# A change to a kernel

A Trainium2 kernel in raw Bass. Each change is traced through the code before it is run; then its result is given, and at the end why.

## The inputs

From the reference program:

~~~python
kernel_name = 'mk_seq_postln_d2_jaxref_r8_347a53'
~~~

The reference program's inputs, by name, type and shape:

~~~text
L0_attn_x: float32 [16, 256, 128]
L0_attn_ln1_g: float32 [128]
L0_attn_ln1_b: float32 [128]
L0_attn_w_qkv: float32 [128, 384]
L0_attn_b_qkv: float32 [384]
L0_attn_w_out: float32 [128, 128]
L0_attn_b_out: float32 [128]
L0_attn_ln2_g: float32 [128]
L0_attn_ln2_b: float32 [128]
L0_attn_w1: float32 [128, 512]
L0_attn_b1: float32 [512]
L0_attn_w2: float32 [512, 128]
L0_attn_b2: float32 [128]
L0_ffn_gate_weight: float32 [8, 128]
L0_ffn_w1: float32 [8, 512, 128]
L0_ffn_b1: float32 [8, 512]
L0_ffn_w2: float32 [8, 128, 512]
L0_ffn_b2: float32 [8, 128]
L1_attn_Wq: float32 [128, 128]
L1_attn_Wk: float32 [128, 128]
L1_attn_Wv: float32 [128, 128]
L1_attn_Wo: float32 [128, 128]
L1_attn_bo: float32 [128]
L1_ffn_gate_w: float32 [128, 8]
L1_ffn_w1: float32 [8, 128, 512]
L1_ffn_b1: float32 [8, 512]
L1_ffn_w2: float32 [8, 512, 128]
L1_ffn_b2: float32 [8, 128]
~~~

## The kernel

This version passes the check below. Parts that the changes do not touch are left out, as marked.

~~~python
import concourse.bass as bass
from concourse import mybir
from contextlib import ExitStack
P = 128
NB, TB, C = 16, 256, 128
T = NB * TB
NT = T // P
H, HD = 16, 8
BK = 64
E, F = 8, 512
FB = F // P
CT = 512
NC_ = T // CT
EPS = 1e-5
NEG = -1e30
KEEP_FROM = 4 * 128 * 6
ROW = C + 6
ROWS_OF = T
BLANKS = 9
NROWS = BLANKS * NC_ * 4 * P
BLANK = 131360.0
BLOCK = 2 * P
NBLK = (2 * T + E * (BLOCK - 1)) // BLOCK
WS = 64.0
XIN = 6
RING = 6
SENT = 4
ALU = mybir.AluOpType
ACT = mybir.ActivationFunctionType
AX = mybir.AxisListType
# ... lines 31 to 38 left out
    def __init__(self, eng, sem, per, b):
        self.eng, self.sem, self.per, self.b, self.n = eng, sem, per, b, 0
    def inc(self, ins):
        ins.then_inc(self.sem, 1)
        self.n += 1
    def wait(self):
        self.eng.wait_ge(self.sem, self.b * self.per + self.n)
    def link(self, ins):
        self.inc(ins)
        self.wait()
class Turn:
    def __init__(self, i, off):
        self.n, self.p, self.half = i * 2 + off, off % 2, i + off // 2
        self.first = isinstance(i, int) and i * 2 + off < 1
        self.early = isinstance(i, int) and i * 2 + off < 2
def wait(eng, sem, value):
    if isinstance(value, int) and value <= 0:
        return
    eng.wait_ge(sem, value)
def settle(eng, passed):
    eng.sem_inc(passed, 1)
class Mem:
    def __init__(self, nc, ctx, tag):
        self.nc, self.ctx, self.tag, self.sems = nc, ctx, tag, []
        ctx.callback(self.clear)
    def clear(self):
        if self.sems:
            self.nc.clear_and_free_semaphores(self.sems)
            self.nc.all_engine_barrier()
    def sb(self, name, shape, dt=F32):
        return self.ctx.enter_context(self.nc.sbuf_tensor(f"{self.tag}__{name}", shape, dt))
    def ps(self, name, shape, dt=F32):
        return self.ctx.enter_context(self.nc.psum_tensor(f"{self.tag}__{name}", shape, dt))
    def sem(self, name):
        self.sems.append(self.nc.alloc_semaphore(f"{self.tag}__{name}"))
        return self.sems[-1]
PACKS = {
# ... lines 76 to 85 left out
def numbers(shape):
    n = 1
    for v in shape:
        n *= v
    return n
# ... lines 91 to 94 left out
    for part, shape in parts:
# ... lines 96 to 113 left out
def parts_0(step):
    for s in range(NB + STAGES_0 - 1):
        for part in PARTS_0:
            for what, stage, k in part:
                if what == "lift":
                    if s > 0:
                        step(what, s - 1, k)
                elif 0 <= s - stage < NB:
                    step(what, s - stage, k)
def attention_0(nc, d, keep):
    with ExitStack() as ctx:
# ... lines 125 to 129 left out
        ident, ident16, identb, causal = keep["ident"], f16["ident16"], bf16["identb"], bf16["causal"]
# ... lines 131 to 152 left out
        S = m.ps("S", [P, 2, 512])
        ST = m.ps("ST", [P, 2, 512])
        OT = m.ps("OT", [P, 512])
        MI = m.ps("MI", [P, 512])
        WA = m.ps("WA", [P, 512])
        WB = m.ps("WB", [P, 512])
        MT = MI[:, 0:256].bitcast(F16).rearrange("p (a b) -> p a b", a=4)
        loaded = m.sem("loaded")
        cleared = m.sem("cleared")
        x_first, x_rest = m.sem("x_first"), m.sem("x_rest")
        xb_done = m.sem("xb_done")
        ln = m.sem("ln")
        var_done = m.sem("var_done")
        rstd_done = m.sem("rstd_done")
        pool_ln = m.sem("pool_ln")
        passed_pool, passed_dve = m.sem("passed_pool"), m.sem("passed_dve")
# ... lines 169 to 189 left out
        LOADS = 10
        def rows_landed(eng, n):
            eng.wait_ge(x_first if n < 2 else x_rest, 16)
        g1, s1 = cols[:, 0:1], cols[:, 1:2]
        scale = float(HD) ** -0.5
        block = ctx.enter_context(nc.Block())
        @block.sync
        def _(sp):
            sp.dma_start(x[:, 0:4, :], d["x"][:, 0:4, :]).then_inc(x_first, 16)
            for dst, src in ((a32[:], d["a32"]), (ident[:], d["ident"]), (a16[:], d["a16"]), (abf[:], d["abf"]),
                             (bo[:], d["b_out"].to_broadcast([P, C])), (bv[:], d["b_v"]),
                             (ks[0][:, :, 0:BK], d["kpad"]), (ks[1][:, :, 0:BK], d["kpad"]),
                             (ks[2][:, :, 0:BK], d["kpad"]),
                             (keep["gate0"][:], d["gate0"])):
                sp.dma_start(dst, src).then_inc(loaded, 16)
            sp.dma_start(x[:, 4:NT, :], d["x"][:, 4:NT, :]).then_inc(x_rest, 16)
        @block.gpsimd
        def _(pool):
# ... lines 208 to 215 left out
            pool.wait_ge(cleared, 4)
            pool.wait_ge(loaded, 16 * LOADS)
            def step(what, n, k):
                if what == "stats":
# ... lines 220 to 222 left out
                    t.link(pool.tensor_scalar(rstd[:], mv[:, :, 1], EPS, 1.0, ALU.add, ALU.mult))
                    pool.tensor_tensor(rstd[:], rstd[:], half[:], ALU.pow).then_inc(rstd_done, 1)
                if what == "norm":
                    rows_landed(pool, n)
                    for a in range(2):
                        ins = pool.tensor_tensor(keep["xs"][:, 2 * n + a, :], x[:, 2 * n + a, :], bo[:], ALU.add)
                    ins.then_inc(xb_done, 1)
                if what == "weights":
                    for u in (2 * k, 2 * k + 1):
# ... lines 232 to 239 left out
        def _(act):
            act.wait_ge(loaded, 16 * LOADS)
            act.wait_ge(cleared, 4)
            def step(what, n, k):
# ... lines 244 to 278 left out
        def _(dve):
            dve.wait_ge(loaded, 16 * LOADS)
            dve.wait_ge(cleared, 4)
            def step(what, n, k):
                if what == "stats":
                    rows_landed(dve, n)
                    wait(dve, rstd_done, n)
                    t = Tally(dve, ln, 3, n)
                    for a in range(2):
# ... lines 288 to 292 left out
                if what == "norm":
                    wait(dve, lift_full, n)
                    dve.wait_ge(rstd_done, n + 1)
                    dve.tensor_scalar(hn[:, 0, :], x[:, 2 * n, :], mv[:, 0, 0:1], rstd[:, 0:1],
                                      ALU.subtract, ALU.mult)
# ... lines 298 to 341 left out
                if what == "output":
                    dve.wait_ge(out_full, n + 1)
                    dve.wait_ge(xb_done, n + 1)
                    t = Tally(dve, x1_own, 1, n)
                    x1, xs = keep["x1"][:, 2 * n:2 * n + 2, :], keep["xs"][:, 2 * n:2 * n + 2, :]
# ... lines 347 to 351 left out
        def _(pe):
            pe.wait_ge(loaded, 16 * LOADS)
            pe.wait_ge(cleared, 4)
            def mi_taken(shifts, backs):
                wait(pe, mt_free, shifts)
                wait(pe, back_free, backs)
            def step(what, n, k):
# ... lines 359 to 375 left out
                if what == "proj":
                    pe.wait_ge(low_done, n + 1)
                    if k == 1:
                        wait(pe, va_done, n)
                        wait(pe, x1_done, n - 3)
                    wait(pe, proj_free, n * 4 + k - 1 if k > 1 else 0)
                    for a in range(2):
                        dst, g, w = (WA, WB)[k % 2][:, a * TB:(a + 1) * TB], 2 * (k % 2) + a, k // 2
# ... lines 384 to 454 left out
M_JOBS = NC_
PAIRS_0 = NC_ * E
JOBS = M_JOBS + PAIRS_0
COUNT_0 = M_JOBS + 2
ROUNDS = 15
FOLD_0 = COUNT_0 + ROUNDS + 6
SPARE = 6
G_RING = 8
BEGIN, END = -4, JOBS + 3
def job(s):
    return ("m", s, 0) if s < M_JOBS else ("e", (s - M_JOBS) // E, (s - M_JOBS) % E)
def is_pair(s):
    return M_JOBS <= s < JOBS
def kept_raw(s):
    return is_pair(s) and s + 1 < FOLD_0
def raw_pair(s):
    i = s - FOLD_0
    return M_JOBS + i if i >= 0 and kept_raw(M_JOBS + i) else None
def folds_0():
    out = []
    for s in range(FOLD_0, JOBS + 1):
        out += [(s, s - 1)]
        if raw_pair(s) is not None:
            out += [(s, raw_pair(s))]
    return out
def places_0():
    order = [j for _, j in folds_0()]
    chunk = lambda j: job(j)[1]
    place = {j: k for k, j in enumerate(order)}
    opens = {j for k, j in enumerate(order) if all(chunk(i) != chunk(j) for i in order[:k])}
    closes = {j: s for k, (s, j) in enumerate(folds_0()) if all(chunk(i) != chunk(j) for i in order[k + 1:])}
    ended = {s + 1: chunk(j) for j, s in closes.items()}
    return place, opens, set(closes), ended
# ... lines 488 to 504 left out
def dense_0(nc, d, keep, gates, rows):
    with ExitStack() as ctx:
        m = Mem(nc, ctx, "d")
        d32, f32 = unpacked(m, "d32")
        b1, cols, b2, bitf = f32["b1"], f32["cols"], f32["b2"], f32["bitf"]
# ... lines 510 to 532 left out
        G = m.sb("G", [P, G_RING, CT])
        blank = m.sb("blank", [P, 1, ROW])
        blanks = rows.rearrange("(i p r) c -> p i r c", p=P, r=4)
        N = NT * E
        L = keep["logits"][:].rearrange("p a e -> p (a e)")
# ... lines 538 to 548 left out
        add = m.sb("add", [P, 1], U32)
# ... lines 550 to 552 left out
        HB = m.ps("HB", [P, 4, CT])
        YB = m.ps("YB", [P, 2, CT])
        PB = m.ps("PB", [P, CT])
        QB = m.ps("QB", [P, CT])
# ... lines 557 to 568 left out
        xa, xs, x1, ident = keep["xa"], keep["xs"], keep["x1"], keep["ident"]
        def toks(c):
            return slice(c * CT, (c + 1) * CT)
        def tiles(c):
            return slice(4 * c, 4 * c + 4)
        def weights_of(s):
            kind, _, e = job(s)
            return E if kind == "m" else e
        def raw(s):
            i = s - M_JOBS
            if i < SPARE:
                return spare[:, i]
            i -= SPARE
            v = (x1 if i < NC_ else xs)[:, tiles(i % NC_), :]
            return v.rearrange("p a c -> p (a c)")
        def left_full(eng, *use):
            eng.wait_ge(s_["pb_full"], left[use] + 1)
        def right_full(eng, *use):
            eng.wait_ge(s_["qb_full"], right[use] + 1)
        block = ctx.enter_context(nc.Block())
        @block.sync
        def _(sp):
            sp.dma_start(d32[:], d["d32"]).then_inc(s_["loaded"], 16)
            for j in range(E + 1):
                wait(sp, s_["w_done"], j - 1)
# ... lines 594 to 597 left out
            for i in range(BLANKS * NC_):
                if i % 4 == 0:
                    sp.wait_ge(s_["counted"], min(i // 4 + 1, ROUNDS + 2))
                sp.dma_start(blanks[:, i], blank[:].to_broadcast([P, 4, ROW])).then_inc(s_["blanked"], 16)
            sp.wait_ge(s_["gt_done"], 1)
            cells = gates.rearrange("e (t j) -> (e t) j", j=P).rearrange("(a p) j -> p a j", p=P)
            sp.dma_start(cells, gT[:]).then_inc(s_["sent"], 16)
# ... lines 605 to 612 left out
        def _(pool):
# ... lines 614 to 617 left out
            for s in range(BEGIN, END):
# ... lines 619 to 622 left out
                if 0 <= s - 1 < M_JOBS or s in ended:
# ... lines 624 to 626 left out
                    t.link(pool.tensor_scalar(rstd[:], mv[:, :, 1], EPS, 1.0, ALU.add, ALU.mult))
                    pool.tensor_tensor(rstd[:], rstd[:], half[:], ALU.pow).then_inc(s_["rstd_done"], 1)
                    done += 1
                c = s + 4
# ... lines 631 to 641 left out
        def _(act):
            act.wait_ge(s_["loaded"], 16)
            def hidden(j):
                kind, _, e = job(j)
                gelu = ACT.Gelu if kind == "m" else ACT.Gelu_apprx_tanh
                q = j % 2
                for f in range(FB):
                    act.wait_ge(s_["h_full"], 4 * j + f + 1)
                    wait(act, s_["lo%d_done" % (f // 2)], j - 1)
                    at = weights_of(j) * FB + f
                    act.activation(hf[:, q, f], HB[:, f], gelu, scale=1.0 / WS,
                                   bias=b1[:, at:at + 1]).then_inc(s_["h_free"], 1)
                    if f % 2:
                        act.wait_ge(s_["h_free"], 4 * j + f + 1)
                        wait(act, s_["y_full"], j - 1)
                        act.activation(hh[:, q, f - 1:f + 1], hf[:, q, f - 1:f + 1],
                                       ACT.Copy).then_inc(s_["hi_done"], 1)
            def split(j):
                act.wait_ge(s_["wl%d" % (j % 2)], 32 * (j // 2 + 1))
                e = (j + E) % (E + 1)
                for a, w in enumerate((w1h, w2h)):
                    ins = act.activation(w[:, e * CT:(e + 1) * CT], stage[:, j % 2, a], ACT.Copy, scale=WS)
                ins.then_inc(s_["w_high"], 1)
            for s in range(BEGIN, END):
                c = s - 1
                if 0 <= c < M_JOBS:
                    act.wait_ge(s_["y_full"], c + 1)
                    wait(act, s_["pb_full"], left[("post", c - 2)] + 1 if c >= 2 else 0)
                    act.activation(accm[:, c % 2], YB[:, c % 2], ACT.Identity, scale=1.0 / WS,
                                   bias=cols[:, 2:3]).then_inc(s_["yf%d" % (c % 2)], 1)
# ... lines 672 to 695 left out
        def _(dve):
            dve.memset(ones[:], 1.0)
            dve.memset(found[:], 0)
            dve.wait_ge(s_["loaded"], 16)
            dve.tensor_scalar(b2s[:], b2, WS, None, ALU.mult).then_inc(s_["b2_done"], 1)
            own = Tally(dve, s_["own"], 0, 0)
            norms = Tally(dve, s_["ln1"], 0, 0)
            first = Tally(dve, s_["ln0"], 0, 0)
            sums = Tally(dve, s_["fold_own"], 0, 0)
            def low(j, i):
                q, f = j % 2, slice(2 * i, 2 * i + 2)
                dve.wait_ge(s_["hi_done"], 2 * j + i + 1)
                wait(dve, s_["y_full"], j - 1)
                dve.tensor_tensor(hl[:, q, f], hf[:, q, f], hh[:, q, f], ALU.subtract).then_inc(s_["lo%d_done" % i], 1)
            def count(n):
                for k in range(n):
                    ins = dve.tensor_scalar(below[:, k], Ls[:], cand[:, k:k + 1].bitcast(F32), None, ALU.is_lt,
                                            ALU.add, accum_out=cnt[:, k:k + 1])
                ins.then_inc(s_["counted"], 1)
# ... lines 715 to 777 left out
            for s in range(BEGIN, END):
# ... lines 779 to 790 left out
                if s == COUNT_0 + ROUNDS + 3:
                    left_full(dve, "gates", 0)
                    dve.tensor_scalar(gT[:].rearrange("p a b -> p (a b)"), PB[:, 0:N], 1.0 / WS, None,
                                      ALU.mult).then_inc(s_["gt_done"], 1)
                    dve.sem_inc(s_["pb_free"], 1)
                if kept_raw(s - 1):
# ... lines 797 to 803 left out
                if post:
# ... lines 805 to 814 left out
                    for a in range(4):
                        ins = dve.bn_aggr(mv[:, a, :], st[:, a, :])
                        ins.then_inc(s_["var_done"], 1) if a == 3 else norms.inc(ins)
                if 0 <= s + 1 < JOBS:
                    low(s + 1, 0)
                if post:
                    closed += 1
                    dve.wait_ge(s_["rstd_done"], closed)
                    for a in range(4):
                        ins = dve.tensor_scalar(xa[:, 4 * c + a, :], r[:, a, :], mv[:, a, 0:1], rstd[:, a:a + 1],
                                                ALU.subtract, ALU.mult)
                        ins.then_inc(s_["xn_done"], 1) if a == 3 else norms.inc(ins)
                c = s + 3
                if 0 <= c < M_JOBS:
# ... lines 829 to 831 left out
                    for a in range(4):
                        ins = dve.tensor_scalar(hn[:, a, :], x1[:, 4 * c + a, :], mv0[:, a, 0:1], rstd0[:, a:a + 1],
                                                ALU.subtract, ALU.mult)
                        ins.then_inc(s_["hn_done"], 1) if a == 3 else first.inc(ins)
                c = s + 4
                if 0 <= c < M_JOBS:
# ... lines 838 to 841 left out
                    for a in range(4):
                        ins = dve.bn_aggr(mv0[:, a, :], st0[:, a, :])
                        ins.then_inc(s_["var0_done"], 1) if a == 3 else first.inc(ins)
                if s == BEGIN or 0 <= s - 5 < E:
                    j = 0 if s == BEGIN else s - 4
                    e = (j + E) % (E + 1)
                    dve.wait_ge(s_["w_high"], j + 1)
                    for a, (high, lo) in enumerate(((w1h, w1l), (w2h, w2l))):
                        cut = slice(e * CT, (e + 1) * CT)
                        ins = dve.scalar_tensor_tensor(out=lo[:, cut], in0=stage[:, j % 2, a], scalar=WS,
                                                       in1=high[:, cut], op0=ALU.mult, op1=ALU.subtract)
# ... lines 853 to 856 left out
        def _(pe):
            def split_product(dst, wh, wl, vh, vl, begin, end):
                pe.matmul(dst, wh, vh, start=begin, stop=False)
                pe.matmul(dst, wh, vl, start=False, stop=False)
                return pe.matmul(dst, wl, vh, start=False, stop=end)
            def hidden(j):
                kind, c, e = job(j)
                pe.wait_ge(s_["xl0_done" if kind == "m" else "xl1_done"], c + 1)
                pe.wait_ge(s_["w_done"], 1 if kind == "m" else e + 2)
                for f in range(FB):
                    wait(pe, s_["h_free"], 4 * j + f - 3)
                    at = (weights_of(j) * FB + f) * P
                    cut = slice(at, at + P)
                    split_product(HB[:, f], w1h[:, cut], w1l[:, cut], xh[:, toks(c)], xl[:, toks(c)], True,
                                  True).then_inc(s_["h_full"], 1)
            def down(j):
                q = j % 2
                wait(pe, s_["yf%d" % q], j // 2)
                for f in range(FB):
                    if f % 2 == 0:
                        pe.wait_ge(s_["lo%d_done" % (f // 2)], j + 1)
                    at = (weights_of(j) * FB + f) * P
                    cut = slice(at, at + P)
                    ins = split_product(YB[:, q], w2h[:, cut], w2l[:, cut], hh[:, q, f], hl[:, q, f], f == 0,
                                        f == FB - 1)
                ins.then_inc(s_["y_full"], 1)
            def turned(bank, full, of):
                for a in range(4):
                    ins = pe.transpose(bank[:, a * P:(a + 1) * P], of(a), ident[:])
                ins.then_inc(s_[full], 1)
            for s in range(BEGIN, END):
# ... lines 888 to 900 left out
                if 0 <= c < M_JOBS:
                    wait(pe, s_["qb_free"], right[("turn", c)])
                    pe.wait_ge(s_["xn_done"], c + 1)
                    turned(QB, "qb_full", lambda a: xa[:, 4 * c + a, :])
                if 0 <= s < JOBS:
                    down(s)
# ... lines 907 to 919 left out
                if 0 <= k <= ROUNDS + 1:
                    n = 3 if 0 < k <= ROUNDS else 1
                    pe.wait_ge(s_["pb_free"], left[("sum", k)])
                    pe.wait_ge(s_["counted"], k + 1)
                    pe.matmul(PB[:, 0:n], ones[:], cnt[:, 0:n], start=True, stop=True).then_inc(s_["pb_full"], 1)
                if k == ROUNDS + 2:
                    pe.wait_ge(s_["pb_free"], left[("gates", 0)])
                    pe.wait_ge(s_["counted"], k + 1)
                    for a in range(2):
                        ins = pe.transpose(PB[:, a * P:(a + 1) * P], gt[:, a * P:(a + 1) * P], ident[:])
                    ins.then_inc(s_["pb_full"], 1)
PARTS_1 = [
# ... lines 932 to 938 left out
LH, GH = 4, 12
GW = GH * HD
def parts_1(step):
    by_step = {"lift": (0, NB - 1), "lower": (4, NB + 4), "join": (4, NB + 5)}
    for s in range(NB + STAGES_1 - 1):
        for part in PARTS_1:
            for what, stage in part:
                if what in by_step:
                    if by_step[what][0] <= s <= by_step[what][1]:
# ... lines 948 to 953 left out
def blocks_1(nc, m, d, keep, rows, parts, out, banks, att):
    SS, BA, BB, BC, BD = banks
    c32, f32 = unpacked(m, "c32")
    estart, before, steps, number, lane = (f32[n] for n in ("estart", "before", "steps", "number", "lane"))
    xa, base, G, ident, ident16 = keep["xa"], keep["base"], keep["G"], keep["ident"], keep["ident16"]
    w1h, w1l, w2h, w2l = (keep[n] for n in ("w1h", "w1l", "w2h", "w2l"))
    b1 = m.sb("b1", [P, E * FB])
    b2 = m.sb("b2", [P, 4 * C])
    many = m.sb("many", [P, E])
    above = m.sb("above", [P, E, 16])
    nblk = m.sb("nblk", [P, E])
    cum = m.sb("cum", [P, E, E])
    end = m.sb("end", [P, E])
    past = m.sb("past", [P, NBLK, E])
    eb = m.sb("eb", [P, NBLK])
    pastn = m.sb("pastn", [P, NBLK, E])
    gone = m.sb("gone", [P, NBLK])
    inside = m.sb("inside", [P, NBLK])
    first = m.sb("first", [P, NBLK])
    own = m.sb("own", [P, NBLK, 2])
    e_in = m.sb("e_in", [P, NBLK])
    row_at = m.sb("row_at", [P, NBLK], I32)
    w_at = m.sb("w_at", [P, NBLK], I32)
    b_at = m.sb("b_at", [P, NBLK], I32)
    words = [m.sb(f"xin{p}", [P, 2, ROW]) for p in range(XIN)]
    xin = [v[:].rearrange("p a c -> p (a c)").bitcast(F16).rearrange("p (a c) -> p a c", a=2) for v in words]
    xt = [m.sb(f"xt{p}", [P, 2, BLOCK], F16) for p in range(3)]
    hf = [m.sb(f"hf{p}", [P, FB, BLOCK]) for p in range(2)]
    hh = [m.sb(f"hh{p}", [P, FB, BLOCK], F16) for p in range(2)]
    hl = [m.sb(f"hl{p}", [P, FB, BLOCK], F16) for p in range(2)]
    which = m.sb("which", [P, 2, 2])
    gsel = m.sb("gsel", [P, 2, 2])
    dest = [m.sb(f"dest{p}", [P, 2], U32) for p in range(RING)]
    gate = [m.sb(f"gate{p}", [P, 2]) for p in range(RING)]
    ys = [m.sb(f"ys{p}", [P, 2, C]) for p in range(RING)]
    gts = m.sb("gts", [P, 2, P])
    NG = NT // 4
    yb = [m.sb(f"yb{q}", [P, 2, 4, C]) for q in range(NG)]
    xo = [m.sb(f"xo{q}", [P, 4, C]) for q in range(NG)]
    st = [m.sb(f"st{p}", [P, 4, 6]) for p in range(2)]
    mv = [m.sb(f"mv{q}", [P, 4, 2]) for q in range(NG)]
    rstd = [m.sb(f"rstd{q}", [P, 4]) for q in range(NG)]
    shift = [m.sb(f"shift{q}", [P, 4]) for q in range(NG)]
    half = m.sb("half", [P, 4])
    TP = [v[:, 0:BLOCK].bitcast(F16).rearrange("p (i t) -> p i t", i=2) for v in (BA, BB)]
    HB = SS[:].rearrange("p (k i) (f t) -> p k i f t", k=2, f=2)
    YB = [v[:, 0:2 * P].rearrange("p (a c) -> p a c", a=2) for v in (BC, BD)]
    SUM = [BA, BB] + [SS[:, i] for i in range(4)] + [BC, BD]
    GT = BC[:, 0:2 * P].rearrange("p (h t) -> p h t", h=2)
    names = ("loaded half_set tab_own table_done tp_full xt_done h_full gelu_done high_own lo_done y_full ys_done "
             "dest_own dest_done gt_full gt_done sum_full st_own var_done "
             "ln_own rstd_done shift_done xo_done stored passed_pool passed_dve act_out dve_out")
    s = {n: m.sem(n) for n in names.split()}
    for p in range(XIN):
        s["landed%d" % p] = m.sem("landed%d" % p)
    for p in range(RING):
        s["scat%d" % p] = m.sem("scat%d" % p)
    for q in range(NG):
        s["got%d" % q] = m.sem("got%d" % q)
    both = parts.rearrange("(k t p) c -> p k t c", k=2, p=P)
    def fetch(eng, k):
        for p in range(RING):
            eng.wait_ge(s["scat%d" % p], 32 * ((NBLK - p + RING - 1) // RING))
        for q in range(NG):
            eng.dma_start(yb[q][:, k], both[:, k, 4 * q:4 * q + 4, :]).then_inc(s["got%d" % q], 16)
    loads = [(c32[:], d["c32"]), (b1[:], d["e1_b1"]), (b2[:], d["e1_b2"])]
    def early(sp):
        for dst, src in loads:
            sp.dma_start(dst, src).then_inc(s["loaded"], 16)
    def sync(sp):
        sp.wait_ge(s["table_done"], 1)
        for b in range(NBLK):
            wait(sp, s["tp_full"], b - XIN + 1)
            wait(sp, s["dest_done"], b - XIN + 1)
            at = sp.value_load(row_at[0:1, b:b + 1], min_val=0, max_val=NROWS - BLOCK)
            if b == 0:
                for p in range(SENT):
                    sp.wait_ge(att["sent%d" % p], NB // 2 // SENT * 128)
            sp.dma_start(words[b % XIN][:], rows[ds(at, BLOCK), :].rearrange("(a p) c -> p a c", p=P)
                         ).then_inc(s["landed%d" % (b % XIN)], 16)
        fetch(sp, 0)
        for q in range(NG):
            sp.wait_ge(s["xo_done"], q + 1)
            sp.dma_start(out[:, 4 * q:4 * q + 4, :], xo[q][:]).then_inc(s["stored"], 16)
        sp.wait_ge(s["stored"], 16 * NG)
    def normal(pool, q):
        pool.wait_ge(s["var_done"], q + 1)
        settle(pool, s["passed_pool"])
        c = Tally(pool, s["ln_own"], 1, q)
        c.link(pool.tensor_scalar(rstd[q][:], mv[q][:, :, 1], EPS, 1.0, ALU.add, ALU.mult))
        pool.tensor_tensor(rstd[q][:], rstd[q][:], half[:], ALU.pow).then_inc(s["rstd_done"], 1)
    def gpsimd(pool):
        pool.memset(half[:], -0.5).then_inc(s["half_set"], 1)
        pool.wait_ge(s["half_set"], 1)
        for b in range(NBLK):
            pool.wait_ge(s["dest_done"], b + 1)
            pool.wait_ge(s["ys_done"], b + 1)
            for a in range(2):
                pool.indirect_dma_start(parts, bass.IndirectOffsetOnAxis(dest[b % RING][:, a:a + 1], 0),
                                        ys[b % RING][:, a, :], None, bounds_check=2 * T - 1,
                                        oob_is_err=False).then_inc(s["scat%d" % (b % RING)], 16)
        for q in range(NG):
            normal(pool, q)
    def scalar(act):
        def turned(b):
            act.wait_ge(s["tp_full"], b + 1)
            wait(act, s["h_full"], 2 * b - 4)
            act.activation(xt[b % 3][:], TP[b % 2], ACT.Copy).then_inc(s["xt_done"], 1)
        def hidden(b):
            at = act.value_load(b_at[0:1, b:b + 1], min_val=0, max_val=(E - 1) * FB)
            for f in range(FB):
                if f % 2 == 0:
                    act.wait_ge(s["h_full"], 2 * b + f // 2 + 1)
                    wait(act, s["lo_done"], 2 * b - 3 + f // 2)
                ins = act.activation(hf[b % 2][:, f], HB[:, b % 2, f // 2, f % 2], ACT.Gelu, scale=1.0 / WS,
                                     bias=b1[:, ds(at + f, 1)])
                if f % 2:
                    ins.then_inc(s["gelu_done"], 1)
        def weighed(b):
            act.wait_ge(s["y_full"], b + 1)
            act.wait_ge(s["dest_done"], b + 1)
            wait(act, s["scat%d" % (b % RING)], 32 * (b // RING))
            for a in range(2):
                ins = act.activation(ys[b % RING][:, a], YB[b % 2][:, a], ACT.Copy, scale=gate[b % RING][:, a:a + 1])
            ins.then_inc(s["ys_done"], 1)
        settle(act, s["act_out"])
        act.wait_ge(s["loaded"], 16 * len(loads))
        act.wait_ge(s["gt_full"], 1)
        act.activation(gts[:], GT, ACT.Copy).then_inc(s["gt_done"], 1)
        act.wait_ge(s["table_done"], 1)
        for b in range(3):
            turned(b)
        hidden(0)
        for b in range(NBLK):
            if b + 1 < NBLK:
                hidden(b + 1)
            if b + 3 < NBLK:
                turned(b + 3)
            weighed(b)
        fetch(act, 1)
        for q in range(NG):
            act.wait_ge(s["shift_done"], q + 1)
            for a in range(4):
                ins = act.activation(xo[q][:, a], SUM[q][:, a * C:(a + 1) * C], ACT.Identity, scale=rstd[q][:, a:a + 1],
                                     bias=shift[q][:, a:a + 1])
            ins.then_inc(s["xo_done"], 1)
    def moved(dve, q):
        dve.wait_ge(s["rstd_done"], q + 1)
        dve.scalar_tensor_tensor(out=shift[q][:], in0=mv[q][:, :, 0], scalar=-1.0, in1=rstd[q][:],
                                 op0=ALU.mult, op1=ALU.mult).then_inc(s["shift_done"], 1)
    def vector(dve):
        settle(dve, s["dve_out"])
        dve.wait_ge(s["loaded"], 16 * len(loads))
        dve.wait_ge(s["dve_out"], 1)
        c = Tally(dve, s["tab_own"], 0, 0)
        c.link(dve.tensor_tensor(many[:], base[:], estart[:], ALU.subtract))
        c.link(dve.tensor_tensor(above[:], many[:, :, None].to_broadcast([P, E, 16]),
                                 steps[:, None, :].to_broadcast([P, E, 16]), ALU.is_gt))
        c.link(dve.tensor_reduce(nblk[:], above[:], AX.X, ALU.add))
        c.link(dve.tensor_tensor(cum[:], before[:], nblk[:, None, :].to_broadcast([P, E, E]), ALU.mult))
        c.link(dve.tensor_reduce(end[:], cum[:], AX.X, ALU.add))
        c.link(dve.tensor_tensor(end[:], end[:], nblk[:], ALU.add))
        c.link(dve.tensor_tensor(past[:], number[:, :, None].to_broadcast([P, NBLK, E]),
                                 end[:, None, :].to_broadcast([P, NBLK, E]), ALU.is_ge))
        c.inc(dve.tensor_reduce(eb[:], past[:], AX.X, ALU.add))
        c.link(dve.tensor_tensor(pastn[:], past[:], nblk[:, None, :].to_broadcast([P, NBLK, E]), ALU.mult))
        c.link(dve.tensor_reduce(gone[:], pastn[:], AX.X, ALU.add))
        c.link(dve.tensor_tensor(inside[:], number[:], gone[:], ALU.subtract))
        c.link(dve.tensor_scalar(inside[:], inside[:], float(BLOCK), None, ALU.mult))
        c.link(dve.scalar_tensor_tensor(out=first[:], in0=eb[:], scalar=float(ROWS_OF), in1=inside[:],
                                        op0=ALU.mult, op1=ALU.add))
        c.link(dve.tensor_scalar(first[:], first[:], float(E * ROWS_OF), None, ALU.min))
        c.inc(dve.tensor_copy(row_at[:], first[:]))
        c.inc(dve.tensor_tensor(own[:], first[:, :, None].to_broadcast([P, NBLK, 2]),
                                lane[:, None, :].to_broadcast([P, NBLK, 2]), ALU.add))
        c.link(dve.tensor_scalar(e_in[:], eb[:], float(E - 1), None, ALU.min))
        c.inc(dve.tensor_scalar(w_at[:], e_in[:], float(FB * P), None, ALU.mult))
        c.link(dve.tensor_scalar(b_at[:], e_in[:], float(FB), None, ALU.mult))
        dve.sem_inc(s["table_done"], 1)
        def target(b):
            p, w = b % RING, words[b % XIN]
            dve.wait_ge(s["landed%d" % (b % XIN)], 16 * (b // XIN + 1))
            wait(dve, s["scat%d" % p], 32 * (b // RING))
            settle(dve, s["passed_dve"])
            c = Tally(dve, s["dest_own"], 3, b)
            c.link(dve.tensor_tensor(which[:], w[:, :, C + 1:C + 3], own[:, b, :, None].to_broadcast([P, 2, 2]),
                                     ALU.is_equal))
            c.inc(dve.scalar_tensor_tensor(out=dest[p][:], in0=which[:, :, 1], scalar=float(T), in1=w[:, :, C],
                                           op0=ALU.mult, op1=ALU.add))
            c.link(dve.tensor_tensor(gsel[:], which[:], w[:, :, C + 3:C + 5], ALU.mult))
            dve.tensor_reduce(gate[p][:], gsel[:], AX.X, ALU.add).then_inc(s["dest_done"], 1)
        def halves(b):
            p = b % 2
            for i in range(2):
                f = slice(2 * i, 2 * i + 2)
                dve.wait_ge(s["gelu_done"], 2 * b + i + 1)
                wait(dve, s["y_full"], b - 1)
                dve.tensor_copy(hh[p][:, f], hf[p][:, f]).then_inc(s["high_own"], 1)
                dve.wait_ge(s["high_own"], 2 * b + i + 1)
                dve.tensor_tensor(hl[p][:, f], hf[p][:, f], hh[p][:, f], ALU.subtract).then_inc(s["lo_done"], 1)
        target(0)
        target(1)
        halves(0)
        for b in range(NBLK):
            if b + 1 < NBLK:
                halves(b + 1)
            if b + 2 < NBLK:
                target(b + 2)
        for q in range(NG):
            dve.wait_ge(s["sum_full"], q + 1)
            c = Tally(dve, s["st_own"], 7, q)
            for a in range(4):
                c.inc(dve.bn_stats(st[q % 2][:, a, :], SUM[q][:, a * C:(a + 1) * C]))
            c.wait()
            settle(dve, s["passed_dve"])
            for a in range(4):
                ins = dve.bn_aggr(mv[q][:, a, :], st[q % 2][:, a, :])
                ins.then_inc(s["var_done"], 1) if a == 3 else c.inc(ins)
            if q:
                moved(dve, q - 1)
        moved(dve, NG - 1)
    def tensor(pe):
        at = {}
        def turned(b):
            pe.wait_ge(s["landed%d" % (b % XIN)], 16 * (b // XIN + 1))
            wait(pe, s["xt_done"], b - 1)
            for i in range(2):
                for a in range(2):
                    ins = pe.transpose(TP[b % 2][:, i, a * P:(a + 1) * P], xin[b % XIN][:, a, i * C:(i + 1) * C],
                                       ident16[:])
            ins.then_inc(s["tp_full"], 1)
        def hidden(b):
            at[b] = pe.value_load(w_at[0:1, b:b + 1], min_val=0, max_val=(E - 1) * FB * P)
            pe.wait_ge(s["xt_done"], b + 1)
            x = xt[b % 3]
            for f in range(FB):
                if f % 2 == 0:
                    wait(pe, s["gelu_done"], 2 * b - 3 + f // 2)
                dst, cut = HB[:, b % 2, f // 2, f % 2], ds(at[b] + f * P, P)
                pe.matmul(dst, w1h[:, cut], x[:, 0], start=True, stop=False)
                pe.matmul(dst, w1h[:, cut], x[:, 1], start=False, stop=False)
                ins = pe.matmul(dst, w1l[:, cut], x[:, 0], start=False, stop=True)
                if f % 2:
                    ins.then_inc(s["h_full"], 1)
        def down(b):
            p = b % 2
            pe.wait_ge(s["lo_done"], 2 * b + 2)
            wait(pe, s["ys_done"], b - 1)
            for a in range(2):
                dst, t = YB[p][:, a], slice(a * P, (a + 1) * P)
                for f in range(FB):
                    cut = ds(at[b] + f * P, P)
                    pe.matmul(dst, hh[p][:, f, t], w2h[:, cut], start=(f == 0), stop=False)
                    pe.matmul(dst, hh[p][:, f, t], w2l[:, cut], start=False, stop=False)
                    ins = pe.matmul(dst, hl[p][:, f, t], w2h[:, cut], start=False, stop=(f == FB - 1))
            ins.then_inc(s["y_full"], 1)
        pe.wait_ge(s["act_out"], 1)
        pe.wait_ge(att["gk_done"], NB // 2)
        for h in range(2):
            ins = pe.transpose(GT[:, h], G[:, 16 * h:16 * h + 16].rearrange("p t e -> p (t e)"), ident[:])
        ins.then_inc(s["gt_full"], 1)
        pe.wait_ge(s["dve_out"], 1)
        pe.wait_ge(s["table_done"], 1)
        for b in range(3):
            turned(b)
        pe.wait_ge(s["gt_done"], 1)
        hidden(0)
        for b in range(NBLK):
            if b + 1 < NBLK:
                hidden(b + 1)
            if b + 3 < NBLK:
                turned(b + 3)
            down(b)
        pe.wait_ge(s["loaded"], 16 * len(loads))
        for q in range(NG):
            part = slice(32 * (q % 4), 32 * (q % 4) + 32)
            if q == 0:
                pe.wait_ge(s["xt_done"], NBLK)
            if q == 2:
                pe.wait_ge(s["gelu_done"], 2 * NBLK)
            if q == 6:
                pe.wait_ge(s["ys_done"], NBLK)
            pe.matmul(SUM[q][:], gts[part, q // 4], b2[part, :], start=True, stop=False)
            pe.matmul(SUM[q][:], ident[:], xa[:, 4 * q:4 * q + 4, :].rearrange("p a c -> p (a c)"), start=False, stop=False)
        for q in range(NG):
            pe.wait_ge(s["got%d" % q], 32)
            for k in range(2):
                ins = pe.matmul(SUM[q][:], ident[:], yb[q][:, k].rearrange("p a c -> p (a c)"), start=False, stop=(k == 1))
            ins.then_inc(s["sum_full"], 1)
    return early, sync, gpsimd, scalar, vector, tensor
def attention_1(nc, d, keep, rows, parts, out, w1, w2):
    with ExitStack() as ctx:
        m = Mem(nc, ctx, "b")
        (b32, f32), (b16, f16), (bbf, bf16) = (unpacked(m, n) for n in ("b32", "b16", "bbf"))
        wql, wkl, wg, wo = f32["wql"], f32["wkl"], f32["wg"], f32["wo"]
        cols = f32["cols"]
        same_head, before, gate1 = f32["same_head"][0:GW], f32["before"], f32["gate1"]
        ident16, identb, causal, causalT = f16["ident16"], bf16["identb"], bf16["causal"], bf16["causalT"]
        ident, xa = keep["ident"], keep["xa"]
        bo = m.sb("bo", [P, P])
        xT = m.sb("xT", [P, TB])
        high = m.sb("high", [P, 2, TB], F16)
        qs = [m.sb(f"qs{p}", [P, TB], F16) for p in range(2)]
        ks = [m.sb(f"ks{p}", [P, TB], F16) for p in range(3)]
        va = [m.sb(f"va{p}", [P, 2, LH, 32]) for p in range(3)]
        gv = m.sb("gv", [P, 2, GW + 1])
        kn = m.sb("kn", [P, 2, GW])
        ke = m.sb("ke", [P, 2, GW])
        kf = m.sb("kf", [P, 2, GW])
        qm = m.sb("qm", [P, 2, GH])
        qd = m.sb("qd", [P, 2, GW])
        qe = m.sb("qe", [P, 2, GW])
        qsum = m.sb("qsum", [P, 2, GH])
        qr = [m.sb(f"qr{p}", [P, 2, GH]) for p in range(3)]
        qT = [m.sb(f"qT{p}", [GW, TB]) for p in range(2)]
        den = m.sb("den", [GW, 3])
        rinv = m.sb("rinv", [GW, 3])
        ctxn = [m.sb(f"ctxn{p}", [GW, 4, GW]) for p in range(2)]
        mx = m.sb("mx", [P, 2, LH])
        mpad = m.sb("mpad", [P, 2, LH, 32], F16)
        q2 = m.sb("q2", [P, 2, P], F16)
        pt = m.sb("pt", [P, LH, 3 * P])
        ots = m.sb("ots", [P, 2 * P])
        rc = m.sb("rc", [P, 2, LH])
        ob = m.sb("ob", [P, 2, C])
        aT = m.sb("aT", [P, TB])
        half = m.sb("half", [P, 2])
        r = m.sb("r", [P, 2, C])
# ... lines 1282 to 1308 left out
        SS = m.ps("SS", [P, LH, 512])
        BA, BB, BC, BD = (m.ps(n, [P, 512]) for n in ("BA", "BB", "BC", "BD"))
        OT, LN = SS[:, 0, 0:2 * P], SS[:, 1, 0:2 * GW]
        MT = BB[:, 0:P].bitcast(F16).rearrange("p (k q) -> p k q", k=2)
        CX = BC[0:GW, 0:3 * (GW + 1)].rearrange("p (u e) -> p u e", u=3)
        names = ("loaded cleared lift_full lift_free lower_full lower_free join_full join_free proj_full high_done "
                 "low_done s_full mx_own max_done mpad_done back_full norm_own ob_done ctx_full ctx_own "
                 "ctx_done qt_full qt_done mt_full q2_done st_full exp_done wide_full "
                 "qd_done ke_done keys_done kf_done qe_done q_own qr_done pv_full ots_done lin_full lin_done xb_done "
                 "r_own var_done pool_ln rstd_done xn_done high_rows rows_done lg_own lg_done ld_done le_done rank_own "
                 "eq_done rank_done chosen_done gk_done sc_own slot_done words_done scaled "
                 "passed_pool passed_dve landed0 landed1 split_high split_low")
        s = {n: m.sem(n) for n in names.split()}
        for p in range(SENT):
            s["sent%d" % p] = m.sem("sent%d" % p)
        def row_free(eng, q):
            wait(eng, s["sent%d" % (q % SENT)], q // SENT * 128)
        keep["ident16"] = ident16
        early, sync, gpsimd, scalar, vector, tensor = blocks_1(nc, Mem(nc, ctx, "c"), d, keep, rows, parts, out,
                                                               (SS, BA, BB, BC, BD), s)
        loads = [(b32[:], d["b32"]), (b16[:], d["b16"]), (bbf[:], d["bbf"]), (bo[:], d["b_bo"].to_broadcast([P, C])),
                 (base[:], d["first_row"])]
        scale = float(HD) ** -0.5
        heads = lambda v: v.rearrange("p a (h e) -> p a h e", e=HD)
        toks = lambda n: slice(n * TB, (n + 1) * TB)
        def ready(eng):
            eng.wait_ge(s["loaded"], 16 * len(loads))
            eng.wait_ge(s["cleared"], 6)
        block = ctx.enter_context(nc.Block())
        @block.sync
        def _(sp):
            for dst, src in loads:
                sp.dma_start(dst, src).then_inc(s["loaded"], 16)
            early(sp)
            def step(what, n):
                if what == "fetch":
                    wait(sp, s["split_low"], n - 1)
                    for a, (src, _, _) in enumerate(split_to):
                        sp.dma_start(stage[:, n % 2, a],
                                     src[:, n * share:(n + 1) * share]).then_inc(s["landed%d" % (n % 2)], 16)
            parts_1(step)
            sync(sp)
        @block.gpsimd
        def _(pool):
# ... lines 1353 to 1366 left out
            def step(what, n):
                if what == "bias":
                    pool.wait_ge(s["lift_full"], n + 1)
                    for a in range(2):
                        ins = pool.tensor_tensor(xa[:, 2 * n + a, :], xa[:, 2 * n + a, :], bo[:], ALU.add)
                    ins.then_inc(s["xb_done"], 1)
                if what == "split":
                    pool.wait_ge(s["split_high"], n + 1)
                    for a, (_, w_high, w_low) in enumerate(split_to):
                        cut = slice(n * share, (n + 1) * share)
                        ins = pool.tensor_tensor(w_low[:, cut], stage[:, n % 2, a], w_high[:, cut], ALU.subtract)
                    ins.then_inc(s["split_low"], 1)
                if what == "rows":
                    pool.wait_ge(s["high_rows"], n + 1)
                    q, a = n // 2, 2 * (n % 2)
                    x = xr[q % SENT]
                    pool.tensor_tensor(x[:, a:a + 2, C:2 * C], xa[:, 2 * n:2 * n + 2, :], x[:, a:a + 2, 0:C],
                                       ALU.subtract).then_inc(s["rows_done"], 1)
                if what == "send0":
                    pool.wait_ge(s["slot_done"], n + 1)
                    pool.wait_ge(s["words_done"], n + 1)
                    pool.wait_ge(s["rows_done"], 2 * n + 2)
                if what in ("send0", "send1"):
                    k = int(what[-1])
                    for a in range(4):
                        pool.indirect_dma_start(rows, bass.IndirectOffsetOnAxis(slot[n % SENT][:, k, a:a + 1], 0),
                                                words[n % SENT][:, a, :], None, bounds_check=NROWS - 1,
                                                oob_is_err=False).then_inc(s["sent%d" % (n % SENT)], 16)
                if what == "join" and n < NB + 4:
                    n = n - 4
                    pool.wait_ge(s["var_done"], n + 1)
                    settle(pool, s["passed_pool"])
                    c = Tally(pool, s["pool_ln"], 1, n)
                    c.link(pool.tensor_scalar(rstd[:], mv[:, :, 1], EPS, 1.0, ALU.add, ALU.mult))
                    pool.tensor_tensor(rstd[:], rstd[:], half[:], ALU.pow).then_inc(s["rstd_done"], 1)
                if what == "rank" and n + 1 < NB // 2:
                    pool.wait_ge(s["eq_done"], n + 1)
                    settle(pool, s["passed_pool"])
                    c = Tally(pool, s["rank_own"], 1, n)
                    c.link(pool.tensor_tensor(eqr[:], eqr[:], before[:, None, :, :].to_broadcast([P, 4, E, E]),
# ... lines 1407 to 1411 left out
        def _(act):
            ready(act)
            def step(what, n):
# ... lines 1415 to 1426 left out
                if what == "weights":
                    act.wait_ge(s["st_full"], n + 1)
                    wait(act, s["pv_full"], n)
                    act.activation(pt[:], SS[:, :, 0:3 * P], ACT.Exp, scale=scale).then_inc(s["exp_done"], 1)
                if what == "features":
                    wait(act, s["kf_done"], n)
# ... lines 1433 to 1475 left out
        def _(dve):
            ready(dve)
            def step(what, n):
# ... lines 1479 to 1510 left out
                if what == "max":
                    dve.wait_ge(s["s_full"], n + 1)
                    c = Tally(dve, s["mx_own"], 2, n)
                    c.inc(dve.tensor_reduce(mx[:, 1], SS[:, :, 0:2 * P], AX.X, ALU.max))
                    dve.tensor_reduce(mx[:, 0], SS[:, :, 2 * P:3 * P], AX.X, ALU.max).then_inc(s["max_done"], 1)
                    dve.wait_ge(s["max_done"], n + 1)
                    wait(dve, s["mt_full"], n)
# ... lines 1518 to 1550 left out
                if what == "join":
# ... lines 1552 to 1560 left out
                    if n < NB + 4:
                        dve.wait_ge(s["xb_done"], n - 3)
                        ins = dve.tensor_tensor(r[:], BB[:, 0:TB].rearrange("p (a c) -> p a c", a=2),
                                                xa[:, 2 * (n - 4):2 * (n - 4) + 2, :], ALU.add)
# ... lines 1565 to 1574 left out
                if what == "norm":
                    dve.wait_ge(s["rstd_done"], n + 1)
                    for a in range(2):
                        ins = dve.tensor_scalar(xa[:, 2 * n + a, :], r[:, a, :], mv[:, a, 0:1], rstd[:, a:a + 1],
# ... lines 1579 to 1626 left out
        def _(pe):
            ready(pe)
            def step(what, n):
# ... lines 1630 to 1652 left out
                if what == "context":
# ... lines 1654 to 1656 left out
                    pe.matmul(CX[:, 2], kf[:, 0], gv[:, 0], start=True, stop=False)
                    pe.matmul(CX[:, 2], kf[0:BK, 1], gv[0:BK, 1], start=False, stop=True).then_inc(s["ctx_full"], 1)
                if what == "scores":
                    pe.wait_ge(s["low_done"], n + 1)
# ... lines 1661 to 1757 left out
def program(nc, d, out):
    gates0 = nc.dram_tensor("gates0", [E, T], F32, kind="Internal").ap()
    rows = nc.dram_tensor("rows", [NROWS, ROW], F32, kind="Internal").ap()
    parts = nc.dram_tensor("parts", [2 * T, C], F32, kind="Internal").ap()
    with ExitStack() as ctx:
        m = Mem(nc, ctx, "keep")
        keep = {"ident": m.sb("ident", [P, P]), "gate0": m.sb("gate0", [P, E]),
                "xa": m.sb("xa", [P, NT, C]), "logits": m.sb("logits", [P, NT, E])}
# ... lines 1766 to 1776 left out
def heads_to_rows(w, rows, copies=(0, 1, 2)):
    import numpy as np
    lead = w.shape[:-1]
    out = np.zeros(lead + (rows, 4, 32), w.dtype)
    v = w.reshape(lead + (rows, 4, HD))
    for r in copies:
        out[..., HD * r:HD * r + HD] = v
    return out.reshape(lead + (rows, P))
# ... lines 1785 to 1809 left out
    row = lambda v: np.ascontiguousarray(np.broadcast_to(np.asarray(v, np.float32), (P, np.size(v))))
# ... lines 1811 to 1827 left out
def pack(name, arrays):
    import numpy as np
    return np.concatenate([arrays[part].reshape(P, -1) for part, _ in PACKS[name][1]], 1)
def layout(a):
# ... lines 1832 to 1879 left out
    b2 = np.zeros((4, E, 4, C), np.float32)
    for t in range(4):
        b2[t, :, t] = a["L1_ffn_b2"]
    out["e1_b2"] = np.tile(b2.reshape(4 * E, 4 * C), (4, 1))
    out["gate0"] = np.ascontiguousarray(a["L0_ffn_gate_weight"].T)
    return out
def kernel(**inputs):
# ... lines 1887 to 1891 left out
    for name, a in layout({k: np.asarray(v) for k, v in inputs.items()}).items():
        a = np.ascontiguousarray(a)
        arrays[name] = a
        d[name] = nc.dram_tensor(name, a.shape, mybir.dt.from_np(a.dtype), kind="ExternalInput").ap()
    tokens = "s (t p) c -> p (s t) c"
    d["x"] = d["x"].rearrange(tokens, p=P)
    out = nc.dram_tensor("out", (NB, TB, C), F32, kind="ExternalOutput").ap()
# ... lines 1899 to 1901 left out
~~~

## The check

Each version is built for the chip and then run in the instruction-level simulator with its race detector on. The run must end, and the outputs must be finite and agree with the reference within bounds. A version can fail by a data race, a semaphore race, a deadlock, NaN or inf, wrong values, a read of memory that it has not written, or a refusal by the build. The simulator fills memory that was never written with NaN and refuses most reads of bytes that still belong to an earlier tile. The race detector takes semaphore waits and drains, with what follows from them, as order. Queue order serves between TensorE's matmuls and transposes, except in the row-tile case below; on another engine it does not order a compute instruction's write after an earlier compute instruction's read, whatever the distance. It also counts as data races, when nothing orders them, two engines on one PSUM bank and 32-partition quadrant, reads included; two matmuls from different row tiles of one tiling mode into one bank and quadrant; and two Pool instructions in which different Q7 cores both read or both write the same 16 partitions, the cores being counted from each operand's start partition. A wait on an engine's compute instruction covers its earlier compute instructions. Most reads of SBUF or PSUM bytes last written under another tensor's name are refused, padding included.

## Change 1, to the kernel above

~~~diff
--- before.py
+++ after.py
@@ -1002,7 +1002,7 @@
     GT = BC[:, 0:2 * P].rearrange("p (h t) -> p h t", h=2)
     names = ("loaded half_set tab_own table_done tp_full xt_done h_full gelu_done high_own lo_done y_full ys_done "
              "dest_own dest_done gt_full gt_done sum_full st_own var_done "
-             "ln_own rstd_done shift_done xo_done stored passed_pool passed_dve act_out dve_out")
+             "ln_own rstd_done shift_done xo_done stored bias_full xb_done joined passed_pool passed_dve act_out dve_out")
     s = {n: m.sem(n) for n in names.split()}
     for p in range(XIN):
         s["landed%d" % p] = m.sem("landed%d" % p)
@@ -1053,7 +1053,12 @@
                                         ys[b % RING][:, a, :], None, bounds_check=2 * T - 1,
                                         oob_is_err=False).then_inc(s["scat%d" % (b % RING)], 16)
         for q in range(NG):
-            normal(pool, q)
+            if q % 2:
+                pool.wait_ge(s["got%d" % q], 32)
+                pool.tensor_tensor(yb[q][:, 0], yb[q][:, 0], yb[q][:, 1], ALU.add).then_inc(s["joined"], 1)
+            if q:
+                normal(pool, q - 1)
+        normal(pool, NG - 1)
     def scalar(act):
         def turned(b):
             act.wait_ge(s["tp_full"], b + 1)
@@ -1130,6 +1135,11 @@
         c.inc(dve.tensor_scalar(w_at[:], e_in[:], float(FB * P), None, ALU.mult))
         c.link(dve.tensor_scalar(b_at[:], e_in[:], float(FB), None, ALU.mult))
         dve.sem_inc(s["table_done"], 1)
+        dve.wait_ge(att["rows_done"], NB)
+        for q in range(NG):
+            dve.wait_ge(s["bias_full"], q + 1)
+            row = xa[:, 4 * q:4 * q + 4, :].rearrange("p a c -> p (a c)")
+            dve.tensor_tensor(row, row, SS[:, q % 4], ALU.add).then_inc(s["xb_done"], 1)
         def target(b):
             p, w = b % RING, words[b % XIN]
             dve.wait_ge(s["landed%d" % (b % XIN)], 16 * (b // XIN + 1))
@@ -1213,10 +1223,16 @@
             ins = pe.transpose(GT[:, h], G[:, 16 * h:16 * h + 16].rearrange("p t e -> p (t e)"), ident[:])
         ins.then_inc(s["gt_full"], 1)
         pe.wait_ge(s["dve_out"], 1)
+        pe.wait_ge(s["gt_done"], 1)
+        pe.wait_ge(s["loaded"], 16 * len(loads))
+        for q in range(NG):
+            part = slice(32 * (q % 4), 32 * (q % 4) + 32)
+            wait(pe, s["xb_done"], q - 3)
+            pe.matmul(SS[:, q % 4], gts[part, q // 4], b2[part, :], start=True, stop=True).then_inc(s["bias_full"], 1)
         pe.wait_ge(s["table_done"], 1)
         for b in range(3):
             turned(b)
-        pe.wait_ge(s["gt_done"], 1)
+        pe.wait_ge(s["xb_done"], NG)
         hidden(0)
         for b in range(NBLK):
             if b + 1 < NBLK:
@@ -1224,22 +1240,22 @@
             if b + 3 < NBLK:
                 turned(b + 3)
             down(b)
-        pe.wait_ge(s["loaded"], 16 * len(loads))
         for q in range(NG):
-            part = slice(32 * (q % 4), 32 * (q % 4) + 32)
             if q == 0:
                 pe.wait_ge(s["xt_done"], NBLK)
             if q == 2:
                 pe.wait_ge(s["gelu_done"], 2 * NBLK)
             if q == 6:
                 pe.wait_ge(s["ys_done"], NBLK)
-            pe.matmul(SUM[q][:], gts[part, q // 4], b2[part, :], start=True, stop=False)
-            pe.matmul(SUM[q][:], ident[:], xa[:, 4 * q:4 * q + 4, :].rearrange("p a c -> p (a c)"), start=False, stop=False)
+            pe.matmul(SUM[q][:], ident[:], xa[:, 4 * q:4 * q + 4, :].rearrange("p a c -> p (a c)"), start=True, stop=False)
         for q in range(NG):
-            pe.wait_ge(s["got%d" % q], 32)
-            for k in range(2):
-                ins = pe.matmul(SUM[q][:], ident[:], yb[q][:, k].rearrange("p a c -> p (a c)"), start=False, stop=(k == 1))
-            ins.then_inc(s["sum_full"], 1)
+            if q % 2:
+                pe.wait_ge(s["joined"], q // 2 + 1)
+            else:
+                pe.wait_ge(s["got%d" % q], 32)
+                pe.matmul(SUM[q][:], ident[:], yb[q][:, 1].rearrange("p a c -> p (a c)"), start=False, stop=False)
+            pe.matmul(SUM[q][:], ident[:], yb[q][:, 0].rearrange("p a c -> p (a c)"), start=False,
+                      stop=True).then_inc(s["sum_full"], 1)
     return early, sync, gpsimd, scalar, vector, tensor
 def attention_1(nc, d, keep, rows, parts, out, w1, w2):
     with ExitStack() as ctx:
~~~

### Trace

1. The hunks in order.
- Names: three semaphores, `bias_full`, `xb_done` and `joined`, join the "c" set.
- Pool tail: for odd q, `yb[q][:, 0]` becomes the sum of its halves, with `joined`; `normal` moves one trip later.
- DVE: after `table_done`, eight in-place adds of `SS[:, q % 4]` into `xa`, with `xb_done`.
- PE head: eight bias matmuls from `gts` and `b2` into SS banks; the waits on `gt_done` and `loaded` move up; `hidden(0)` now waits on `xb_done` at NG.
- PE tail: the bias matmul is gone, the `xa` matmul takes `start=True`, and odd q reads one half of `yb`.

2. Names. With T = 4096 and NT = 32, NG is 8. The "c" set had 28 names plus 6 `landed`, 6 `scat` and 8 `got`, 48 in all; now 51. The "b" set is 66 names plus 4 `sent`, 70. That makes 121. The Trainium skill's overview gives the 256 on the core, of which some are reserved; three more are no visible strain. `att["xb_done"]` and `s["xb_done"]` live in different dicts with different tags ("b__", "c__"). No clash.

3. Is SS free when the first bias matmul writes it? Attention's readers of SS are ACT (`pt` from SS) and DVE (`mx` from SS). PE waits `act_out`, then `dve_out` at 1, then `gt_done` at 1. The `gt_done` increment rides on the ACT instruction `act.activation(gts[:], GT, ACT.Copy)`, behind all of ACT's attention reads, so it covers them. For DVE the order rests on `settle(dve, s["dve_out"])`, a `sem_inc`.
Does such an increment order earlier DVE reads? The Trainium skill's PSUM page warns that an increment on a trailing nop is no completion signal. But DVE's read of SS in "max" carries `max_done`, DVE waits on it itself (`dve.wait_ge(s["max_done"], n + 1)`), and only later reaches the settle. That read is complete and ordered before `dve_out`. Any other DVE read of SS, such as one through OT or LN, is in left-out lines and cannot be checked individually.

4. Bias matmul operands. `gts[part, q // 4]` is [32, 128] and `b2[part, :]` is [32, 512], both starting at partition 32*(q%4): 0, 32, 64, 96. The output is 512 fp32, one bank. `gts` is complete by `gt_done`; `b2` is the third load, covered by `loaded` at 48.
Do different row tiles meet in one bank? q = 0 uses row tile 0, bank 0; q = 1 row tile 1, bank 1; q = 4 row tile 0, bank 0; q = 7 row tile 3, bank 3. A bank always sees the same row tile. Closed.

5. Bank reuse by hand. q = 0 to 3 wait for nothing, since q - 3 is at most 0. q = 4 waits `xb_done` at 1, so DVE has read bank 0; q = 5 waits for 2; q = 7 waits for 4, so bank 3 is read. DVE reading bank 0 while PE writes bank 1 is two banks. ACT meanwhile is at `table_done` and `turned`, in BA and BB; its read of BC ended by `gt_done`.
`hidden(0)` writes HB, which is SS, after `pe.wait_ge(s["xb_done"], NG)`, eight adds. No collision.

6. DVE add legality. `row` is [P, 512] from four consecutive tiles of `xa`, and `SS[:, q % 4]` is [P, 512]. There is one PSUM input and one SBUF input, with the output in SBUF. The skill's PSUM page allows at most one tensor input from PSUM on VectorE. In place with the same pattern, each element lands where it was read. Legal.

7. Who still reads `xa` when DVE overwrites it? Pool's "rows" reads it for `xr` and increments `rows_done` once per n. "send0" for n = 7 waits `2 * n + 2` = 16 = NB, so the total of 16 matches `dve.wait_ge(att["rows_done"], NB)`. That wait covers Pool's earlier "bias" accesses too.
The high half precedes: Pool's "rows" waits `high_rows` at n + 1, so whichever engine made those copies is behind. PE reads of `xa` in attention precede the bias matmul on PE, and `bias_full` covers earlier PE instructions. Any ACT reader is behind `gt_done`, which PE waited on before incrementing `bias_full`.
DVE's own "norm" writes are reads-after-write on the same engine. The skill's VectorE page says the drain alone does not make those safe. Pool's final read of `xa` needs the normalised values; the lines linking `xn_done` to `high_rows` are left out, but the passing "rows" read must sit behind that write, and `rows_done` carries it to DVE.

8. Are the values moved to the experts changed? Row words hold the high and low halves of `xa`, finished by `rows_done` at 16, before any add. The indirect DMAs read `words`, not `xa`. Experts get the un-biased activations, as before. At the tail PE reads `xa` with the bias already in: SUM = (xa + gts·b2) + yb0 + yb1, the same sum up to rounding.

9. Can the new head deadlock? PE waits `gt_done`, which needs only `gt_full` (PE, already issued) and `loaded` on ACT. `loaded` comes from `early(sp)`, issued before SP's attention steps. DVE reaches the adds after `table_done`, which needs `dve_out` and `loaded`. `rows_done` needs Pool's attention steps, which lie before Pool's block loop. PE q = 4 needs add 0, which needs `bias_full` at 1, already issued. PE then finds `table_done` set. ACT's `turned(0)` waits on `tp_full`, which PE gives after the loop. No cycle.

10. Pool tail, by hand. q = 0: nothing. q = 1: `got1` at 32, join, `joined` 1, `normal(0)` on `var_done` 1. q = 2: `normal(1)` on `var_done` 2. q = 3: `joined` 2, `normal(2)`. q = 7: `joined` 4, `normal(6)`, then `normal(7)`.
PE: q = 0 needs `got0`; q = 1 needs `joined` at 1; q = 3 at 2; q = 7 at 4. Does Pool ever sit in a `normal` that needs a join it has not made? `normal(2)` at q = 3 needs sums 0 to 2, with only join 1. `normal(1)` needs sum 1, join 1, already made. `normal(7)` follows join 7. DVE at trip q waits through `moved` for rstd q - 1, which Pool gives after `var_done` q. The chain advances. The Tally index b = 0..7 still comes in order, so `ln_own` counts agree.

11. `yb` accesses. SP loads k = 0 and ACT loads k = 1, 16 each on `got%d`; Pool's wait for 32 means both landed. PE reads odd `yb[q][:, 0]` only after `joined`, which follows Pool's completion. Even q still waits `got` at 32. The Pool operands are all SBUF from partition 0, [P, 4, C]; each Q7 core keeps its own partitions, so no cross-core overlap arises. The output aliases in0 exactly.

12. Tail accumulation. Each SUM bank opens with `start=True` on a K = 128 identity matmul, which clears the bank's bits and overwrites; later ones add. Even q: xa, yb1, yb0 with `stop`; odd q: xa, joined half with `stop`. Eight banks, one group each. The waits on `xt_done`, `gelu_done` and `ys_done` at q = 0, 2, 6 remain. The `loaded` wait removed here is met earlier on the same queue. `xa` is final by `xb_done` at 8.

13. Weighing. No fault is found. The riskiest new access is the in-place DVE write to `xa`, closed by `dve.wait_ge(att["rows_done"], NB)` together with `bias_full`; next is the early use of SS, closed by `gt_done`, `dve_out` and the `xb_done` waits. Residual doubt lies in left-out attention lines that read `xa` or SS. The forecast is that the version passes.

Verdict before the run: it passes the check (chance of passing: 88 in 100).

### Result

The version passed the check. It also gave the right result on a Trainium2 chip.

## Why change 1 passed

A near version failed with a data race:

~~~text
RaceCondition: Single-core race (core 0)
WRITE(keep__xa) without proper synchronization with prior op READ(keep__xa) which is Pool instruction #461, but this WRITE is only synchronized with Pool instructions through #460.
Prior Instruction I-14557 :  PL TensorTensor wait:S[b__high_rows]>=15 out=[dt.float16@b__xr3_set+128:[[1072, 128], [268, 2], [1, 128]]] in=[dt.float32@keep__xa_set+3584:[[4096, 128], [1, 256]], dt.float16@b__xr3_set:[[1072, 128], [268, 2], [1, 128]]] op=AluOpType.subtract  update:S[b__rows_done]++1
[cut]
~~~

From that version to this one:

~~~diff
--- before.py
+++ after.py
@@ -1136,4 +1136,5 @@
         c.link(dve.tensor_scalar(b_at[:], e_in[:], float(FB), None, ALU.mult))
         dve.sem_inc(s["table_done"], 1)
+        dve.wait_ge(att["rows_done"], NB)
         for q in range(NG):
             dve.wait_ge(s["bias_full"], q + 1)
~~~

The new adds overwrite `xa` in place while Pool's "rows" step may still be reading it to form the low half in `xr`. Nothing else the adds wait on covers the last of those reads: `bias_full` comes from PE, which had not waited for them, directly or through another engine.

What keeps it right is `dve.wait_ge(att["rows_done"], NB)`. "rows" increments `rows_done` once per n, 16 times in all, so a count of 16 means every Pool read has completed. The deciding rule comes from the task's check: only waits and drains, with what follows from them, give order between engines.

The near version differs by that single line. Its message names Pool instruction #461, waiting on `b__high_rows` at 15, so n = 14. It reads `keep__xa` at +3584 = 28 * 128, tiles 28 and 29, and updates `rows_done`. Those tiles belong to q = 7, so the unordered write is likely the last add; the message does not print the writer. It was synchronized with Pool only through #460, one instruction short.

The other new risk, SS before `hidden(0)`, is closed by `pe.wait_ge(s["xb_done"], NG)` and the wait at q - 3. Removing those is not run.

The trace in hindsight. The forecast was right. Step 7 decided it: it counted 16 `rows_done` increments against NB and named the wait whose absence makes the near version race. Step 7 leaned on left-out lines for the order of "norm" writes before `high_rows`, step 3 for other DVE reads of SS; step 9 takes the place of Pool's block loop after attention from a call that is not printed. The pass settles these for the simulator's check, and the right result on a chip agrees, though one chip result does not prove the order.

To carry over. When a change updates a shared buffer in place on another engine, list every engine that still reads the old value and find, for each, a completion wait that reaches its last read; here the last Pool "rows" reads needed the full count of 16.
